# A change to a kernel

A Trainium2 kernel in raw Bass. Each change is traced through the code before it is run; then its result is given, and at the end why.

## The inputs

From the reference program:

~~~python
kernel_name = 'mk_adj_ffn_d1_adj_r2_6c1e4a'
~~~

The reference program's inputs, by name, type and shape:

~~~text
x: float32 [2048, 512]
adj: float32 [2048, 2048]
L0_gnn_W_seq: float32 [512, 512]
L0_gnn_a1: float32 [32]
L0_gnn_a2: float32 [32]
L0_gnn_W_out: float32 [512, 512]
L0_gnn_b_out: float32 [512]
L0_ffn_g1: float32 [512]
L0_ffn_w_qkv: float32 [512, 1536]
L0_ffn_w_o: float32 [512, 512]
L0_ffn_g2: float32 [512]
L0_ffn_w_router: float32 [512, 8]
L0_ffn_w1: float32 [8, 512, 1024]
L0_ffn_w2: float32 [8, 1024, 512]
~~~

## The kernel

This version passes the check below. Parts that the changes do not touch are left out, as marked.

~~~python
from contextlib import ExitStack
import concourse.bass as bass
import numpy as np
from concourse import mybir
F32 = mybir.dt.float32
F32R = mybir.dt.float32r
BF16 = mybir.dt.bfloat16
I32 = mybir.dt.int32
U32 = mybir.dt.uint32
ALU = mybir.AluOpType
ACT = mybir.ActivationFunctionType
AX = mybir.AxisListType.X
ds = bass.ds
P = 128
N, D = 2048, 512
T = N // P
KD = D // P
H, DH = 16, 32
LN_EPS, RMS_EPS = 1e-5, 1e-6
ALPHA = 0.2
BANK = 512
# ... lines 22 to 29 left out
    def sb(self, name, shape, dt=F32):
        return self.ctx.enter_context(self.nc.sbuf_tensor(f"{self.name}_{name}", shape, dt))
# ... lines 32 to 35 left out
        self.eng, self.sem, self.n = eng, sem, 0
# ... lines 37 to 43 left out
def stage_sequence(nc, sem, keep, x, adj, w_seq, a1, a2):
    seq, adjT, s1, s2 = keep["seq"], keep["adjT"], keep["s1"], keep["s2"]
    with Stage(nc, "a") as st:
        X = keep["V"]
# ... lines 48 to 63 left out
        link, sd_ready, ve_ready = sem("a_link"), sem("a_sd_ready"), sem("a_ve_ready")
# ... lines 65 to 71 left out
        ident, ident_b = keep["ident"], keep["ident_b"]
        consts = keep["consts_ready"]
        with nc.Block() as block:
# ... lines 75 to 87 left out
            def _(pool):
# ... lines 89 to 91 left out
                for m in (ident, ident_b):
                    pool.affine_select(out=m[:, :], in_=m[:, :], compare_op=ALU.not_equal, fill=1.0,
                                       base=0, pattern=[[-1, P]], channel_multiplier=1).then_inc(consts, 1)
            @block.scalar
            def _(act):
# ... lines 97 to 102 left out
                def store(t):
                    act.wait_ge(turned[t % 2], t // 2 + 1)
                    act.activation(adjT[:, :, t * P:(t + 1) * P],
                                   ps_a[t % 2][:, :].rearrange("p (j q) -> p j q", q=P),
                                   ACT.Copy).then_inc(stored[t % 2], 1)
# ... lines 108 to 119 left out
            def _(dve):
# ... lines 121 to 132 left out
                for t in range(T):
                    dve.tensor_scalar(X[:, t, :], X[:, t, :], mv[:, t, 0:1], rstd[:, t:t + 1],
                                      ALU.subtract, ALU.mult).then_inc(xn_ready, 1)
                dve.wait_ge(a_in, 32)
                for t in range(T):
# ... lines 138 to 145 left out
                    for n in range(2):
                        dve.tensor_tensor(prod[n][:, :, :], sv, arow[n][:, None, :].to_broadcast([P, H, DH]),
                                          ALU.mult).then_inc(prod_done, 1)
                    for n, s in enumerate((s1, s2)):
                        dve.wait_ge(prod_done, 4 * t + n + 1)
                        dve.tensor_reduce(s[:, t, :], prod[n][:, :, :], AX, ALU.add).then_inc(prod_done, 1)
                    dve.wait_ge(prod_done, 4 * t + 4)
            @block.tensor
            def _(pe):
# ... lines 155 to 164 left out
                def turn(t):
# ... lines 166 to 192 left out
def stage_factors(nc, sem, keep, uac_dram):
    s1, s2, ident = keep["s1"], keep["s2"], keep["ident"]
    fB, fD, bias, Dp = (keep[n] for n in ("B", "D", "bias", "Dp"))
    with Stage(nc, "f") as st:
# ... lines 197 to 200 left out
        M = st.sb("M", [P, H])
# ... lines 202 to 207 left out
        link, pm_ready, pmT, dg_ready, M_full = (sem("f_" + n) for n in ("link", "pm", "pmT", "dg", "M"))
        sv_ready, u_ready, ac_ready, d_ready, exp_done, turned, rows_ready, rows_out = (
            sem("f_" + n) for n in ("sv", "u", "ac", "d", "exp", "turned", "rows", "out"))
        with nc.Block() as block:
            @block.vector
            def _(dve):
                lk = Link(dve, link)
                lk(dve.memset(ones[:, :], 1.0))
                dve.tensor_reduce(pm[:, :], s2[:, :, :].rearrange("p t h -> p h t"), AX, ALU.max).then_inc(pm_ready, 1)
                dve.wait_ge(pmT, 1)
                lk(dve.tensor_reduce(gm[:, :], p0[0:H, 0:P], AX, ALU.max))
                dve.tensor_scalar(dg[:, :], ident[0:H, 0:H], gm[:, :], None, ALU.mult).then_inc(dg_ready, 1)
# ... lines 220 to 222 left out
                dve.sem_inc(sv_ready, 1)
# ... lines 224 to 226 left out
                dve.sem_inc(u_ready, 1)
# ... lines 228 to 230 left out
                dve.sem_inc(ac_ready, 1)
# ... lines 232 to 241 left out
            def _(act):
# ... lines 243 to 246 left out
                act.activation(uac[:, 1:3, :, :], uac[:, 1:3, :, :], ACT.Exp).then_inc(exp_done, 1)
            @block.tensor
            def _(pe):
                pe.wait_ge(pm_ready, 1)
                pe.transpose(p0[0:H, 0:P], pm[:, :], ident[:, :]).then_inc(pmT, 1)
                pe.wait_ge(link, 1)
# ... lines 253 to 255 left out
                for n in range(6):
                    if n == 0:
                        pe.wait_ge(u_ready, 1)
                    if n == 2:
                        pe.wait_ge(exp_done, 1)
# ... lines 261 to 271 left out
def stage_masks(nc, sem, keep, uac_dram, near_dram):
# ... lines 273 to 275 left out
    with Stage(nc, "m") as st:
# ... lines 277 to 280 left out
        R = work[:, :].rearrange("p (t c) -> p t c", t=T)
        U = work[:, 0:2 * BANK].rearrange("p (n i) -> p n i", n=2)
        S = [st.sb(f"S{i}", [P, T, SPLITS, C], BF16) for i in range(2)]
# ... lines 284 to 295 left out
        setup, link = sem("m_setup"), sem("m_link")
# ... lines 297 to 308 left out
        with nc.Block() as block:
            @block.gpsimd
            def _(pool):
                pool.memset(pick[:, :, :], 1.0).then_inc(setup, 1)
                pool.memset(pick3[:, :], 0.0).then_inc(setup, 1)
                pool.memset(dscale[:, :], 0.0).then_inc(setup, 1)
                for r in range(2):
                    pool.memset(den[r][:, :, :], 0.0).then_inc(setup, 1)
                pool.wait_ge(setup, 5)
                pool.affine_select(out=pick[:, :, :], in_=pick[:, :, :], compare_op=ALU.is_ge, fill=0.0, base=0,
                                   pattern=[[-TILE, 4], [0, TILE]], channel_multiplier=1).then_inc(setup, 1)
                for s in range(SPLITS):
                    pool.affine_select(out=pick3[:, :], in_=pick3[:, :], compare_op=ALU.not_equal, fill=1.0,
                                       base=-H * s, pattern=[[-1, H]], channel_multiplier=1).then_inc(setup, 1)
                    pool.wait_ge(setup, 7 + s)
                pool.affine_select(out=pick[:, :, :], in_=pick[:, :, :], compare_op=ALU.is_ge, fill=0.0, base=5,
                                   pattern=[[TILE, 4], [0, TILE]], channel_multiplier=-1).then_inc(setup, 1)
            @block.sync
            def _(sp):
                def row(n, h):
                    return uac_dram[n, h:h + 1, :]
                def load_u(h):
# ... lines 331 to 334 left out
                    sp.dma_start(ub[h % 2][:, :], row(0, h).to_broadcast([P, N])).then_inc(u_in[h % 2], 16)
                def load_scales(h):
                    if h >= 1:
                        sp.wait_ge(h_ready, h)
                    else:
                        sp.wait_ge(setup, 10)
# ... lines 341 to 353 left out
                def store(h):
                    sp.wait_ge(h_ready, h + 1)
                    for c in range(4):
                        sp.dma_start(hT[TILE * (h % 4):TILE * (h % 4 + 1), h // 4, c * BANK:(c + 1) * BANK],
                                     U[c * TILE:(c + 1) * TILE, 0, :]).then_inc(h_sent, 16)
# ... lines 359 to 381 left out
            def _(dve):
# ... lines 383 to 396 left out
                def negate(h):
# ... lines 398 to 400 left out
                    dve.tensor_scalar(den[r][:, :, SPLITS:2 * SPLITS], S[r][:, :, :, 2 * DH + 1], -1.0, None,
                                      ALU.mult).then_inc(s_ready[r], 1)
# ... lines 403 to 416 left out
                def take(h):
# ... lines 418 to 421 left out
                    dve.tensor_tensor(dsum[:, :], dn[h % 2][:, :], dscale[:, :], ALU.mult).then_inc(dsum_ready, 1)
                    lk(dve.tensor_tensor(U[:, :, :], bd[h % 2][:, :].rearrange("p (n i) -> p n i", n=2),
                                         scale[:, :, :], ALU.mult))
                    dve.sem_inc(taken[h % 2], 1)
                    lk(dve.tensor_tensor(U[:, 0, :], U[:, 0, :], U[:, 1, :], ALU.add))
                def divide(h):
# ... lines 428 to 430 left out
                    dve.tensor_tensor(U[:, 0, :], U[:, 0, :], rec[:, :], ALU.mult).then_inc(h_ready, 1)
# ... lines 432 to 434 left out
                def near_scale(c):
# ... lines 436 to 438 left out
                    cut = slice(c * BANK, (c + 1) * BANK)
                    dve.tensor_tensor(crow[0:H, cut], crow[0:H, cut], gbank[c][0:H, :], ALU.mult).then_inc(near_ready, 1)
# ... lines 441 to 447 left out
                dve.wait_ge(setup, 10)
# ... lines 449 to 471 left out
            def _(pe):
# ... lines 473 to 480 left out
                def spread(out, lhs, rhs, c, **flags):
# ... lines 482 to 486 left out
                pe.wait_ge(setup, 10)
# ... lines 488 to 491 left out
                for h in range(H):
# ... lines 493 to 499 left out
                    for j in range(T):
                        n = h * T + j
                        first, last = j == 0, j == T - 1
# ... lines 503 to 521 left out
                    pe.sem_inc(full[r], 1)
                total(H - 1)
def stage_gnn_output(nc, sem, keep, x, w_out, b_out, g1, xe_dram):
    hT, X1, xgT, mv, rstd, ident = (keep[n] for n in ("hT", "X1", "xgT", "mv", "rstd", "ident"))
    with Stage(nc, "o") as st:
# ... lines 527 to 540 left out
        link, full, low_ready, exp_ready, x1_ready = (sem("o_" + n) for n in ("link", "full", "low", "exp", "x1"))
        ve_ready, sd_ready, y_ready, ms_ready, xg_ready, t_full, t_ready = (
            sem("o_" + n) for n in ("ve", "sd", "y", "ms", "xg", "tf", "tr"))
        with nc.Block() as block:
# ... lines 545 to 579 left out
            def _(dve):
                lk = Link(dve, link)
# ... lines 582 to 601 left out
                dve.sem_inc(ve_ready, 1)
                dve.wait_ge(sd_ready, 1)
                root_of_inverse(dve, lk, rstd, sd, ve)
                for t in range(T):
                    dve.tensor_scalar(Y[:, t, :], X1[:, t, :], mv[:, t, 0:1], rstd[:, t:t + 1],
                                      ALU.subtract, ALU.mult).then_inc(y_ready, 1)
                dve.wait_ge(ms_ready, T)
                lk(dve.tensor_scalar(ve[:, :], ms[:, :], 1.0 / D, RMS_EPS, ALU.mult, ALU.add))
                dve.sem_inc(ve_ready, 1)
                dve.wait_ge(sd_ready, 2)
                root_of_inverse(dve, lk, rms, sd, ve)
                for t in range(T):
                    dve.scalar_tensor_tensor(Y[:, t, :], Y[:, t, :], rms[:, t:t + 1], grow[:, :],
                                             ALU.mult, ALU.mult).then_inc(xg_ready, 1)
            @block.tensor
            def _(pe):
# ... lines 618 to 628 left out
                for t in range(T):
# ... lines 630 to 632 left out
                    for k in range(KD):
                        mm = pe.transpose(ps_t[t % 2][:, k * P:(k + 1) * P], Y[:, t, k * P:(k + 1) * P], ident[:, :])
                    mm.then_inc(t_full, 1)
EXPERTS, FFN, TOP, CAP = 8, 1024, 2, 640
ROWS = 3 * DH
NC = N // BANK
def stage_qkv(nc, sem, keep, w_qkv, cos, sin, parts_dram):
    xgT, V = keep["xgT"], keep["V"]
    with Stage(nc, "q") as st:
        W = st.sb("w", [P, KD, 3 * D])
        C, S = st.sb("cos", [P, N]), st.sb("sin", [P, N])
        raw = [st.sb(f"raw{i}", [P, BANK]) for i in range(2)]
        swap = [st.sb(f"swap{i}", [P, BANK]) for i in range(2)]
        turn = [st.sb(f"turn{i}", [P, BANK]) for i in range(2)]
# ... lines 647 to 651 left out
        link, full, v_done, raw_ready, cos_done, parts_ready = (
            sem("q_" + n) for n in ("link", "full", "v", "raw", "cosd", "parts"))
        sent = [sem(f"q_sent{i}") for i in range(2)]
        jobs = [(m, g, c) for m in range(2) for g in range(KD) for c in range(NC)]
        with nc.Block() as block:
            @block.sync
            def _(sp):
# ... lines 659 to 663 left out
                for n, (m, g, c) in enumerate(jobs):
                    sp.wait_ge(parts_ready, n + 1)
                    for z, part in enumerate((hi, lo)):
                        sp.dma_start(parts_dram[2 * m + z, g * P:(g + 1) * P, c * BANK:(c + 1) * BANK],
                                     part[n % 2][:, :].bitcast(F32)).then_inc(sent[n % 2], 16)
# ... lines 669 to 671 left out
            def _(pe):
# ... lines 673 to 680 left out
                for n, (m, g, c) in enumerate(jobs):
# ... lines 682 to 698 left out
                    act.wait_ge(full, T + n + 1)
                    if n >= 2:
                        act.wait_ge(cos_done, n - 1)
                        act.wait_ge(parts_ready, n - 1)
                    act.activation(raw[n % 2][:, :], ps[n % 4][:, :], ACT.Copy).then_inc(raw_ready, 1)
            @block.gpsimd
            def _(pool):
                pool.wait_ge(t_in, 32)
                for n, (m, g, c) in enumerate(jobs):
                    pool.wait_ge(raw_ready, n + 1)
                    if n >= 2:
                        pool.wait_ge(parts_ready, n - 1)
                    pool.tensor_tensor(turn[n % 2][:, :], raw[n % 2][:, :], C[:, c * BANK:(c + 1) * BANK],
                                       ALU.mult).then_inc(cos_done, 1)
            @block.vector
            def _(dve):
                lk = Link(dve, link)
                dve.wait_ge(t_in, 32)
                for n, (m, g, c) in enumerate(jobs):
                    r = n % 2
                    dve.wait_ge(raw_ready, n + 1)
                    lk(dve.stream_shuffle(swap[r][:, :], raw[r][:, :], [d ^ 1 for d in range(32)]))
                    lk(dve.tensor_tensor(swap[r][:, :], swap[r][:, :], S[:, c * BANK:(c + 1) * BANK], ALU.mult))
                    dve.wait_ge(cos_done, n + 1)
                    lk(dve.tensor_tensor(swap[r][:, :], swap[r][:, :], turn[r][:, :], ALU.add))
                    if n >= 2:
                        dve.wait_ge(sent[r], 32 * (n // 2))
                    lk(dve.tensor_copy(hi[r][:, :], swap[r][:, :]))
                    dve.tensor_tensor(lo[r][:, :], swap[r][:, :], hi[r][:, :].bitcast(F32), ALU.subtract).then_inc(parts_ready, 1)
def stage_attention(nc, sem, keep, parts_dram, o_dram):
    V, ident, ident_b = keep["V"], keep["ident"], keep["ident_b"]
    SCALE = float(DH) ** -0.5
    BIG = -1e30
    STEPS = []
    for c in range(NC):
# ... lines 734 to 748 stand in the diff
        Q = [[st.sb(f"Q{r}{hh}", [P, N], F32R) for hh in range(2)] for r in range(2)]
        K = [[st.sb(f"K{r}{hh}", [P, N], F32R) for hh in range(2)] for r in range(2)]
        v = [st.sb(f"v{r}", [P, T, 2, DH]) for r in range(2)]
        E = [[st.sb(f"E{s}{hh}", [P, 2, BANK]) for hh in range(2)] for s in range(2)]
# ... lines 753 to 764 stand in the diff
        v_free = [sem(f"t_v_free{r}") for r in range(2)]
# ... lines 766 to 808 stand in the diff
                main(LAST, 0, (LAST, 1))
                main(LAST, 1, None)
                for i in range(2):
                    sp.wait_ge(o_sent[i], 32 + 32 * (H // 2) * NC // 2)
            @block.gpsimd
            def _(pool):
                pool.memset(triq[:, :], 0.0).then_inc(setup, 1)
                pool.memset(trik[:, 0:P], BIG).then_inc(setup, 1)
                pool.memset(trik[:, P:2 * P], 0.0).then_inc(setup, 1)
                pool.memset(ones[:, :], 1.0).then_inc(setup, 1)
                pool.wait_ge(setup, 8)
                pool.affine_select(out=triq[:, :], in_=triq[:, :], compare_op=ALU.is_ge, fill=BIG,
                                   base=0, pattern=[[-1, P]], channel_multiplier=1).then_inc(setup, 1)
                pool.affine_select(out=trik[:, P:2 * P], in_=trik[:, P:2 * P], compare_op=ALU.is_ge, fill=BIG,
                                   base=0, pattern=[[1, P]], channel_multiplier=-1).then_inc(setup, 1)
                for r in range(2):
                    pool.sem_inc(v_free[r], 1)
                with pool.Fori(0, H // 4) as j:
                    for r in range(2):
                        pool.wait_ge(v_free[r], j + 1)
                        col = (j * 4 + 2 * r) * DH
                        pool.tensor_copy(v[r][:, :, :, :].rearrange("p t h d -> p t (h d)"),
                                         V[:, :, ds(col, 2 * DH)]).then_inc(v_in[r], 1)
            @block.scalar
            def _(act):
                for hh in range(2):
                    act.sem_inc(exp_done[hh], 1)
                def main(j, r):
                    base = j * (2 * NS) + r * NS
                    for s, (c, kt, off, w) in enumerate(STEPS):
                        for hh in range(2):
                            act.wait_ge(s_full[hh], base + s + 1)
                            act.wait_ge(pv_done, base + s + 1)
                            act.activation(E[s % 2][hh][:, :, 0:w],
                                           ps_s[hh][:, :].rearrange("p (b n) -> p b n", b=2)[:, :, 0:w],
                                           ACT.Exp, scale=SCALE).then_inc(exp_done[hh], 1)
                with act.Fori(0, H // 4) as j:
                    for r in range(2):
                        main(j, r)
            @block.vector
            def _(dve):
                lk = Link(dve, link)
                for r in range(2):
# ... lines 852 to 858 stand in the diff
                def copy(j, r, c):
                    i = c % 2
# ... lines 861 to 894 stand in the diff
                    main(j, 1, (j + 1, 0))
                lk.restart()
                main(LAST, 0, (LAST, 1))
                main(LAST, 1, None)
# ... lines 899 to 923 stand in the diff
                    for b in range(2):
                        o = b * BANK
                        mm = pe.matmul(ps_s[hh][:, o:o + w], K[r][hh][0:K1, (kt + b) * P:(kt + b + 1) * P],
                                       Q[r][hh][0:K1, q0:q0 + w], start=True, stop=not diag)
                        if diag and b == 0:
                            mm = pe.matmul(ps_s[hh][:, o:o + P], ident_b[:, :], trik[:, P:2 * P], start=False, stop=True)
                        if diag and b == 1:
                            mm = pe.matmul(ps_s[hh][:, o:o + 2 * P], ident_b[:, :], trik[:, :], start=False, stop=True)
                    mm.then_inc(s_full[hh], 1)
# ... lines 933 to 944 stand in the diff
                            mm = pe.matmul(ps_o[c % 2][g:g + DH, off:off + w], lhs, E[s % 2][hh][:, b, 0:w],
                                           start=(kt + b == 0), stop=(kt + b == 4 * c + 3))
# ... lines 947 to 977 stand in the diff
                    main(j, 0, (j, 1))
                    main(j, 1, (j + 1, 0))
                main(LAST, 0, (LAST, 1))
                main(LAST, 1, None)
def stage_router(nc, sem, keep, w_o, g2, w_router, o_dram, rec_dram, res_dram):
    X1, Z, mv, rstd, prob, ident = (keep[n] for n in ("X1", "Z", "mv", "rstd", "prob", "ident"))
    with Stage(nc, "r") as st:
        W, Wr = st.sb("w", [P, KD, D]), st.sb("wr", [P, KD, EXPERTS])
        oT = st.sb("oT", [P, KD, N])
        share = st.sb("share", [P, H * N // P])
        by = [st.sb(f"by{c}", [P, KD, BANK]) for c in range(2)]
        grow = st.sb("grow", [P, D])
        y0 = [st.sb(f"y0{i}", [P, D]) for i in range(2)]
        square = st.sb("square", [P, D])
        zT = [st.sb(f"zT{i}", [P, KD, P]) for i in range(2)]
        ms, ve, sd, rms = (st.sb(n, [P, T]) for n in ("ms", "ve", "sd", "rms"))
        lg = st.sb("lg", [P, T, EXPERTS])
        top, total = st.sb("top", [P, T, 1]), st.sb("total", [P, T, 1])
        ps = [st.ps(f"p{i}", [P, BANK]) for i in range(4)]
        ps_t = [st.ps(f"t{i}", [P, BANK]) for i in range(2)]
        ps_l = st.ps("l", [P, BANK])
        o_in = [sem(f"r_o_in{c}") for c in range(NC)]
        by_in = [sem(f"r_by_in{c}") for c in range(2)]
        den_in, share_ready, share_out, o_ready = (sem("r_" + n) for n in ("den_in", "share", "share_out", "o_ready"))
        w_in, link, full, y_ready, ms_ready, ve_ready, sd_ready, z_ready, zT_full, zT_ready = (
            sem("r_" + n) for n in ("w_in", "link", "full", "y", "ms", "ve", "sd", "z", "zTf", "zTr"))
        lg_full, res_ready, res_out, shifted, exp_done = (sem("r_" + n) for n in ("lg", "res", "res_out", "shift", "exp"))
        with nc.Block() as block:
            @block.sync
            def _(sp):
                ov = o_dram.rearrange("(h d) n -> h d n", d=DH + 1)
                sp.dma_start(share[:, :], ov[:, DH, :].rearrange("h (b q) -> h b q", b=P // H)).then_inc(den_in, 16)
                ok = ov.rearrange("(k g) d n -> g d k n", k=KD)
                for c in range(NC):
                    for g in range(P // DH):
                        sp.dma_start(oT[g * DH:(g + 1) * DH, :, c * BANK:(c + 1) * BANK],
                                     ok[g, 0:DH, :, c * BANK:(c + 1) * BANK]).then_inc(o_in[c], 16)
# ... lines 1015 to 1023 left out
            def _(pool):
                pool.wait_ge(share_ready, 1)
                pool.dma_start(rec_dram.rearrange("h (b q) -> (h b) q", b=P // H), share[:, :]).then_inc(share_out, 16)
                pool.wait_ge(share_out, 16)
                rv = rec_dram.rearrange("(k g) n -> g k n", k=KD)
                for c in range(NC):
                    if c >= 2:
                        pool.wait_ge(o_ready, c - 1)
                    for g in range(P // DH):
                        pool.dma_start(by[c % 2][g * DH:(g + 1) * DH, :, :],
                                       rv[g, :, c * BANK:(c + 1) * BANK].partition_broadcast(DH)).then_inc(by_in[c % 2], 16)
# ... lines 1035 to 1038 left out
            def _(pe):
# ... lines 1040 to 1055 left out
                for t in range(T):
# ... lines 1057 to 1059 left out
                    for k in range(KD):
                        mm = pe.transpose(ps_t[t % 2][:, k * P:(k + 1) * P], Z[:, t, k * P:(k + 1) * P], ident[:, :])
# ... lines 1062 to 1066 left out
            def _(act):
# ... lines 1068 to 1081 left out
                act.activation(lg[:, :, :], lg[:, :, :], ACT.Exp).then_inc(exp_done, 1)
            @block.vector
            def _(dve):
                lk = Link(dve, link)
                dve.wait_ge(den_in, 16)
                dve.reciprocal(share[:, :], share[:, :]).then_inc(share_ready, 1)
                for t in range(T):
                    if t % 4 == 0:
                        c = t // 4
                        dve.wait_ge(o_in[c], 16 * (P // DH))
                        dve.wait_ge(by_in[c % 2], 16 * (P // DH) * (c // 2 + 1))
                        part = oT[:, :, c * BANK:(c + 1) * BANK]
                        dve.tensor_tensor(part, part, by[c % 2][:, :, :], ALU.mult).then_inc(o_ready, 1)
                    lk(dve.tensor_scalar(y0[t % 2][:, :], X1[:, t, :], mv[:, t, 0:1], rstd[:, t:t + 1],
                                         ALU.subtract, ALU.mult))
# ... lines 1097 to 1099 left out
                lk(dve.tensor_scalar(ve[:, :], ms[:, :], 1.0 / D, RMS_EPS, ALU.mult, ALU.add))
                dve.sem_inc(ve_ready, 1)
# ... lines 1102 to 1104 left out
                for t in range(T):
                    dve.wait_ge(res_ready, t + 1)
                    dve.scalar_tensor_tensor(Z[:, t, :], Z[:, t, :], rms[:, t:t + 1], grow[:, :],
                                             ALU.mult, ALU.mult).then_inc(z_ready, 1)
                dve.wait_ge(lg_full, T)
                pl = ps_l[:, 0:T * EXPERTS].rearrange("p (t e) -> p t e", e=EXPERTS)
                lk(dve.tensor_reduce(top[:, :, :], pl, AX, ALU.max))
                lk(dve.tensor_tensor(lg[:, :, :], pl, top[:, :, :].to_broadcast([P, T, EXPERTS]), ALU.subtract))
                dve.sem_inc(shifted, 1)
                dve.wait_ge(exp_done, 1)
                lk(dve.tensor_reduce(total[:, :, :], lg[:, :, :], AX, ALU.add))
                lk(dve.reciprocal(total[:, :, :], total[:, :, :]))
                lk(dve.tensor_tensor(prob[:, :, :], lg[:, :, :], total[:, :, :].to_broadcast([P, T, EXPERTS]), ALU.mult))
FAR = 1 << 20
def stage_slots(nc, sem, keep, xe_dram):
    Z, prob, gate, place = (keep[n] for n in ("Z", "prob", "gate", "place"))
    E = EXPERTS
    with Stage(nc, "s") as st:
# ... lines 1123 to 1128 left out
        more = st.sb("more", [P, E], I32)
        room = st.sb("room", [P, E])
        first = st.sb("first", [P, E])
        onesb, before = st.sb("onesb", [P, P], BF16), st.sb("before", [P, P], BF16)
# ... lines 1133 to 1135 left out
        index = st.sb("index", [P, 2, T], U32)
        ps_c = st.ps("c", [P, BANK])
        ps_p = st.ps("p", [P, BANK])
        setup, link, hit_ready, counted, kept_ready, placed, index_ready, scattered = (
            sem("s_" + n) for n in ("setup", "link", "hit", "counted", "kept", "placed", "index", "scattered"))
        BITS = list(range(29, -1, -1))
        flat = lambda a: a[:, :, :].rearrange("p t e -> p (t e)")
        with nc.Block() as block:
            @block.gpsimd
            def _(pool):
                pool.memset(lower[:, :, :], 1.0).then_inc(setup, 1)
                pool.memset(onesb[:, :], 1.0).then_inc(setup, 1)
                pool.memset(before[:, :], 1.0).then_inc(setup, 1)
                for e in range(E):
                    pool.memset(first[:, e:e + 1], float(e * CAP)).then_inc(setup, 1)
                pool.wait_ge(setup, 3 + E)
                pool.affine_select(out=lower[:, :, :], in_=lower[:, :, :], compare_op=ALU.is_gt, fill=0.0,
                                   base=0, pattern=[[1, E], [-1, E]], channel_multiplier=0).then_inc(setup, 1)
                pool.affine_select(out=before[:, :], in_=before[:, :], compare_op=ALU.is_gt, fill=0.0,
                                   base=0, pattern=[[1, P]], channel_multiplier=-1).then_inc(setup, 1)
                for c in range(TOP):
                    pool.wait_ge(index_ready, c + 1)
                    for t in range(T):
                        pool.indirect_dma_start(out=xe_dram, out_offset=bass.IndirectOffsetOnAxis(ap=index[:, c, t:t + 1], axis=0),
# ... lines 1160 to 1163 left out
            def _(dve):
                lk = Link(dve, link)
                dve.wait_ge(setup, 5 + E)
                mine = prob[:, :, :, None].to_broadcast([P, T, E, E])
                other = prob[:, :, None, :].to_broadcast([P, T, E, E])
                dve.tensor_tensor(above[:, :, :, :], other, mine, ALU.is_gt)
                lk(dve.tensor_tensor(equal[:, :, :, :], other, mine, ALU.is_equal))
                lk(dve.tensor_tensor(equal[:, :, :, :], equal[:, :, :, :],
                                     lower[:, None, :, :].to_broadcast([P, T, E, E]), ALU.mult))
                lk(dve.tensor_tensor(above[:, :, :, :], above[:, :, :, :], equal[:, :, :, :], ALU.add))
                lk(dve.tensor_reduce(rank[:, :, :], above[:, :, :, :], AX, ALU.add))
                lk(dve.tensor_scalar(sel[:, :, :], rank[:, :, :], TOP - 0.5, None, ALU.is_lt))
                lk(dve.tensor_tensor(G[:, :, :], prob[:, :, :], sel[:, :, :], ALU.mult))
                lk(dve.memset(thr[:, :], 0))
                for n, bit in enumerate(BITS):
# ... lines 1179 to 1182 left out
                    lk(dve.tensor_reduce(room[:, :], ps_c[:, 0:T * E].rearrange("p (t e) -> p e t", e=E), AX, ALU.add))
                    lk(dve.tensor_scalar(more[:, :], room[:, :], CAP - 0.5, None, ALU.is_gt))
                    lk(dve.copy_predicated(thr[:, :], more[:, :], cand[:, :]))
# ... lines 1186 to 1189 left out
                dve.sem_inc(hit_ready, 1)
                lk(dve.tensor_tensor(tie[:, :, :], tie[:, :, :], sel[:, :, :], ALU.mult))
                lk(dve.tensor_copy(keptb[:, :, :], tie[:, :, :]))
                dve.sem_inc(kept_ready, 1)
                dve.wait_ge(counted, len(BITS) + 1)
                lk(dve.tensor_reduce(room[:, :], ps_c[:, 0:T * E].rearrange("p (t e) -> p e t", e=E), AX, ALU.add))
# ... lines 1196 to 1202 left out
                dve.sem_inc(kept_ready, 1)
# ... lines 1204 to 1206 left out
                for c in range(TOP):
# ... lines 1208 to 1218 left out
                    dve.sem_inc(index_ready, 1)
            @block.tensor
            def _(pe):
                pe.wait_ge(setup, 5 + E)
# ... lines 1223 to 1235 left out
HC = CAP // 2
def stage_experts(nc, sem, keep, w1, w2, xe_dram, ye_dram):
    ident = keep["ident"]
    with Stage(nc, "e") as st:
# ... lines 1240 to 1260 left out
        with nc.Block() as block:
            @block.sync
            def _(sp):
                def load(e, first=False):
                    if not first:
                        sp.wait_ge(w1_ready, e * 4)
                    sp.dma_start(w1r[:, :, :], w1[ds(e, 1), :, :].rearrange("e (k p) f -> p (e k) f", p=P)).then_inc(w1_in, 16)
                    if not first:
                        sp.wait_ge(x_full, e * ST)
                    sp.dma_start(xe[:, :, :], xe_dram[ds(e * CAP, CAP), :].rearrange("(s p) d -> p s d", p=P)).then_inc(xe_in, 16)
                    if not first:
                        sp.wait_ge(w2_ready, e * 4)
                    sp.dma_start(w2r[:, :, :], w2[ds(e, 1), :, :].rearrange("e (f p) d -> p (e f) d", p=P)).then_inc(w2_in, 16)
# ... lines 1274 to 1277 left out
            def _(pool):
                with pool.Fori(0, EXPERTS) as e:
                    for s in range(ST):
                        pool.wait_ge(y_ready, e * ST + s + 1)
                        pool.dma_start(ye_dram[ds(e * CAP + s * P, P), :], ye[s % 2][:, :]).then_inc(y_sent[s % 2], 16)
                        pool.wait_ge(y_sent[s % 2], e * (16 * (3 if s % 2 == 0 else 2)) + 16 * (s // 2 + 1))
            def split_plan(eng, which, e, n, high):
                raw, parts, cut, arrived, used, hs, rs = (
                    (w1r, w1s, w1c, w1_in, w1_used, w1_high, w1_ready) if which == 1 else
                    (w2r, w2s, w2c, w2_in, w2_used, w2_high, w2_ready))
                if high:
# ... lines 1289 to 1291 left out
                    eng.activation(cut(parts[0], n), cut(raw, n), ACT.Copy).then_inc(hs, 1)
# ... lines 1293 to 1318 left out
            def _(dve):
                def inputs(e):
                    for n in range(4):
                        split_plan(dve, 1, e, n, False)
                    for s in range(ST):
                        dve.wait_ge(x_high, e * ST + s + 1)
                        cut = xT[0][:, :, s * P:(s + 1) * P]
# ... lines 1326 to 1328 left out
                def hidden(e):
                    for n in range(HN):
# ... lines 1331 to 1334 left out
                        cut = slice(half * HC, (half + 1) * HC)
                        dve.scalar_tensor_tensor(hT[1][:, f, cut], ps_h[n % 4][:, 0:HC], 0.0,
                                                 hT[0][:, f, cut].bitcast(F32), ALU.max, ALU.subtract).then_inc(h_ready, 1)
# ... lines 1338 to 1356 left out
            def _(pe):
                pe.sem_inc(w1_used, 1)
                pe.sem_inc(w2_used, 1)
                def turn(e, first=False):
# ... lines 1361 to 1369 left out
                def hidden(e, first=False):
# ... lines 1371 to 1388 left out
                    pe.sem_inc(w1_used, 1)
                def outputs(e, first=False):
# ... lines 1391 to 1405 left out
                    pe.sem_inc(w2_used, 1)
# ... lines 1407 to 1416 left out
def stage_combine(nc, sem, keep, res_dram, ye_dram, out):
    gate, place = keep["gate"], keep["place"]
    R = 4
    with Stage(nc, "c") as st:
        base = st.sb("base", [P, T, D])
        part = [[st.sb(f"part{i}{c}", [P, D]) for c in range(TOP)] for i in range(R)]
        base_in = [sem(f"c_base_in{i}") for i in range(4)]
        got = [sem(f"c_got{i}") for i in range(R)]
        link, used, done, sent = (sem("c_" + n) for n in ("link", "used", "done", "sent"))
        rv = res_dram.rearrange("(t p) d -> p t d", p=P)
        ov = out.rearrange("(t p) d -> p t d", p=P)
        with nc.Block() as block:
            @block.sync
            def _(sp):
                for c in range(4):
                    sp.dma_start(base[:, 4 * c:4 * c + 4, :], rv[:, 4 * c:4 * c + 4, :]).then_inc(base_in[c], 16)
                for t in range(0, T, 2):
                    sp.wait_ge(done, t + 2)
                    sp.dma_start(ov[:, t:t + 2, :], base[:, t:t + 2, :]).then_inc(sent, 16)
# ... lines 1436 to 1446 left out
            def _(dve):
                lk = Link(dve, link)
                for t in range(T):
# ... lines 1450 to 1455 left out
                    dve.sem_inc(used, 1)
                    dve.sem_inc(done, 1)
# ... lines 1458 to 1464 left out
def program(nc, ins, outs, scratch, upto=99):
    sems = {}
    ctx = ExitStack()
    with ctx:
        def sem(name):
            if name not in sems:
                sems[name] = nc.alloc_semaphore(name=name)
            return sems[name]
        def recycle():
            nc.clear_and_free_semaphores(list(sems.values()))
# ... lines 1475 to 1478 left out
            keep["ident"], keep["ident_b"] = whole.sb("ident", [P, P]), whole.sb("ident_b", [P, P], BF16)
# ... lines 1480 to 1529 left out
~~~

## The check

Each version is built for the chip and then run in the instruction-level simulator with its race detector on. The run must end, and the outputs must be finite and agree with the reference within bounds. A version can fail by a data race, a semaphore race, a deadlock, NaN or inf, wrong values, a read of memory that it has not written, or a refusal by the build. The simulator fills memory that was never written with NaN and refuses most reads of bytes that still belong to an earlier tile.

## Change 1, to the kernel above

~~~diff
--- before.py
+++ after.py
@@ -734,15 +734,41 @@
         STEPS += [(c, kt, 0, BANK) for kt in range(0, 4 * c, 2)]
         STEPS += [(c, 4 * c, 0, BANK), (c, 4 * c + 2, 2 * P, 2 * P)]
     NS = len(STEPS)
+    BEGIN = {c: min(s for s in range(NS) if STEPS[s][0] == c) for c in range(NC)}
     END = {c: max(s for s in range(NS) if STEPS[s][0] == c) for c in range(NC)}
-    PIECES = [(hh, t, ch, BANK if ch < t // 4 else (t % 4 + 1) * P)
-              for hh in range(2) for t in range(T) for ch in range(t // 4 + 1)]
-    NP = len(PIECES)
-    FROM, TO = 3, 16
-    share = [0] * NS
-    for p in range(NP):
-        share[FROM + p * (TO - FROM) // NP] += 1
-    GAPS = 4
+    def pieces(c):
+        return [(hh, t, ch, BANK if ch < t // 4 else (t % 4 + 1) * P)
+                for hh in range(2) for t in range(4 * c, 4 * c + 4) for ch in range(c + 1)]
+    ENTRIES, LATE = [], 2
+    for c in range(NC):
+        mine = [("piece", p) for p in pieces(c)]
+        if c:
+            mine.insert(LATE, ("turn", c - 1))
+        ENTRIES += mine
+    ENTRIES.append(("turn", NC - 1))
+    NE = len(ENTRIES)
+    LAST_OF = {c: max(i for i, (kind, p) in enumerate(ENTRIES) if kind == "piece" and p[1] // 4 == c) for c in range(NC)}
+    TURN = {c: ENTRIES.index(("turn", c)) for c in range(NC)}
+    ahead = LAST_OF[1] + 1 + 20 + 1
+    spread = [[0, 0, 0] for _ in range(NS)]
+    left = NE - ahead - 1
+    for s in range(9):
+        for g, n in enumerate((1, 1, 2)):
+            more = 1 if ENTRIES[ahead + sum(map(sum, spread))][0] == "turn" else 0
+            spread[s][g] = n + more
+    assert sum(map(sum, spread)) == left, (left, spread)
+    OWN = [list(x) for x in spread]
+    OWN[9][2] = 1
+    NEXT = [[0, 0, 0] for _ in range(NS)]
+    NEXT[9][2] = 2
+    NEXT[10] = [2, 2, 2]
+    at = 8
+    for s in range(11, NS):
+        for g, n in enumerate((1, 1, 2)):
+            more = 1 if any(e[0] == "turn" for e in ENTRIES[at:at + n]) else 0
+            NEXT[s][g] = n + more
+            at += n + more
+    assert at == ahead, (at, ahead)
     K1 = ROWS + 1
     OUT = DH + 1
     with Stage(nc, "t") as st:
@@ -753,12 +779,13 @@
         ones = st.sb("ones", [P, DH])
         triq, trik = st.sb("triq", [P, P], BF16), st.sb("trik", [P, 2 * P], BF16)
         rm = st.sb("rm", [P, 2, T, NC])
-        m = st.sb("m", [P, 2 * T])
-        mT = st.sb("mT", [2 * T, P], F32R)
+        m = st.sb("m", [P, 2, 4])
+        mT = st.sb("mT", [8, P], F32R)
         out = [st.sb(f"out{i}", [P, BANK]) for i in range(2)]
         ps_s = [st.ps(f"s{hh}", [P, 2 * BANK]) for hh in range(2)]
         ps_o = [st.ps(f"o{i}", [P, BANK]) for i in range(2)]
         ps_m = [st.ps(f"m{i}", [P, BANK]) for i in range(2)]
+        first_in = [sem(f"t_first_in{c}") for c in range(NC)]
         stack_in = [sem(f"t_stack_in{r}") for r in range(2)]
         stack_free = [sem(f"t_stack_free{r}") for r in range(2)]
         v_in = [sem(f"t_v_in{r}") for r in range(2)]
@@ -766,43 +793,57 @@
         m_in = [sem(f"t_m_in{r}") for r in range(2)]
         s_full = [sem(f"t_s_full{hh}") for hh in range(2)]
         exp_done = [sem(f"t_exp{hh}") for hh in range(2)]
-        pv_done, o_copied, piece_full, piece_read, m_ready, mT_full, mT_ready, setup, link = (
-            sem("t_" + n) for n in ("pv", "o_copied", "pf", "pr", "m_ready", "mTf", "mTr", "setup", "link"))
+        pv_done, o_copied, entry_full, entry_read, m_ready, mT_ready, setup, link = (
+            sem("t_" + n) for n in ("pv", "o_copied", "ef", "er", "m_ready", "mTr", "setup", "link"))
         o_sent = [sem(f"t_o_sent{i}") for i in range(2)]
         LAST = H // 4 - 1
         with nc.Block() as block:
             @block.sync
             def _(sp):
-                def load(j, r):
+                def stacks(j, r):
                     for hh in range(2):
                         row = (j * 4 + 2 * r + hh) * DH
                         for dst, order in ((Q[r][hh], (0, 0, 1)), (K[r][hh], (2, 3, 2))):
                             for b, part in enumerate(order):
-                                sp.dma_start(dst[b * DH:(b + 1) * DH, :].bitcast(F32),
-                                             parts_dram[part, ds(row, DH), :]).then_inc(stack_in[r], 16)
+                                yield dst[b * DH:(b + 1) * DH, :].bitcast(F32), parts_dram[part, ds(row, DH), :]
+                def load(j, r):
+                    for dst, src in stacks(j, r):
+                        sp.dma_start(dst, src).then_inc(stack_in[r], 16)
+                def load_first():
+                    for c in range(NC):
+                        for dst, src in stacks(0, 0):
+                            cut = slice(c * BANK, (c + 1) * BANK)
+                            sp.dma_start(dst[:, cut], src[:, cut]).then_inc(first_in[c], 16)
                 def store(j, r, c):
                     sp.wait_ge(o_copied, j * 2 * NC + r * NC + c + 3)
                     for hh in range(2):
                         row = (j * 4 + 2 * r + hh) * OUT
                         sp.dma_start(o_dram[ds(row, OUT), c * BANK:(c + 1) * BANK],
                                      out[c % 2][64 * hh:64 * hh + OUT, :]).then_inc(o_sent[c % 2], 16)
-                def maxima(j, r):
-                    sp.wait_ge(mT_ready, j * 2 + r + 1)
+                def maxima(j, r, c):
+                    sp.wait_ge(mT_ready, j * (2 * NC) + r * NC + c + 1)
                     for hh in range(2):
-                        sp.dma_start(Q[r][hh][ROWS:K1, :].bitcast(F32).rearrange("p (t q) -> p t q", t=T),
-                                     mT[hh * T:(hh + 1) * T, :].bitcast(F32)).then_inc(m_in[r], 16)
+                        sp.dma_start(Q[r][hh][ROWS:K1, c * BANK:(c + 1) * BANK].bitcast(F32)
+                                     .rearrange("p (t q) -> p t q", t=4),
+                                     mT[4 * hh:4 * hh + 4, :].bitcast(F32)).then_inc(m_in[r], 16)
                 def main(j, r, following):
-                    for c in range(NC):
-                        if c == NC - 1:
-                            if following is not None:
-                                maxima(*following)
-                            if j is not LAST:
-                                sp.wait_ge(stack_free[r], j + 1)
-                                load(j + 1, r)
-                        store(j, r, c)
-                load(0, 0)
+                    maxima(j, r, 2)
+                    store(j, r, 0)
+                    store(j, r, 1)
+                    maxima(j, r, 3)
+                    if following is not None:
+                        maxima(*following, 0)
+                    store(j, r, 2)
+                    if following is not None:
+                        maxima(*following, 1)
+                    if j is not LAST:
+                        sp.wait_ge(stack_free[r], j + 1)
+                        load(j + 1, r)
+                    store(j, r, 3)
+                load_first()
+                maxima(0, 0, 0)
+                maxima(0, 0, 1)
                 load(0, 1)
-                maxima(0, 0)
                 with sp.Fori(0, LAST) as j:
                     main(j, 0, (j, 1))
                     main(j, 1, (j + 1, 0))
@@ -852,7 +893,7 @@
                     for hh in range(2):
                         dve.memset(K[r][hh][ROWS:K1, :].bitcast(F32), 1.0).then_inc(setup, 1)
                 lk(dve.memset(rm[:, :, :, :], -3e38))
-                dve.sem_inc(piece_read, 2)
+                dve.sem_inc(entry_read, 2)
                 dve.sem_inc(o_copied, 2)
                 for i in range(2):
                     dve.sem_inc(o_sent[i], 32)
@@ -861,34 +902,44 @@
                     dve.wait_ge(pv_done, j * (2 * NS) + r * NS + END[c] + 3)
                     dve.wait_ge(o_sent[i], j * (32 * NC) + r * (16 * NC) + (c // 2) * 32 + 32)
                     dve.tensor_copy(out[i][:, :], ps_o[i][:, :]).then_inc(o_copied, 1)
-                def piece(j, r, p):
-                    hh, t, ch, w = PIECES[p]
-                    dve.wait_ge(piece_full, j * (2 * NP) + r * NP + p + 1)
-                    dve.tensor_reduce(rm[:, hh, t, ch:ch + 1], ps_m[p % 2][:, 0:w], AX, ALU.max).then_inc(piece_read, 1)
-                def maxima(j, r, first=False):
-                    dve.wait_ge(piece_read, j * (2 * NP) + r * NP + NP + 2)
-                    lk(dve.tensor_reduce(m[:, :], rm[:, :, :, :].rearrange("p h t c -> p (h t) c"), AX, ALU.max))
-                    lk(dve.tensor_scalar(m[:, :], m[:, :], -1.0, None, ALU.mult))
-                    dve.sem_inc(m_ready, 1)
-                    dve.wait_ge(mT_full, j * 2 + r + 1)
-                    if not first:
-                        dve.wait_ge(m_in[1 - r], (j * 32 + 32) if r else (j * 32))
-                    lk(dve.tensor_copy(mT[:, :], ps_m[0][0:2 * T, 0:P]))
-                    dve.sem_inc(mT_ready, 1)
+                def entry(j, r, i, first=False):
+                    kind, what = ENTRIES[i]
+                    dve.wait_ge(entry_full, j * (2 * NE) + r * NE + i + 1)
+                    if kind == "turn":
+                        c = what
+                        if c >= 1:
+                            dve.wait_ge(m_in[r], j * (32 * NC) + 32 * c)
+                        elif r == 1:
+                            dve.wait_ge(m_in[0], j * (32 * NC) + 32 * NC)
+                        elif not first:
+                            dve.wait_ge(m_in[1], j * (32 * NC))
+                        lk(dve.tensor_copy(mT[:, :], ps_m[i % 2][0:8, 0:P]))
+                        dve.sem_inc(mT_ready, 1)
+                        dve.sem_inc(entry_read, 1)
+                        return
+                    hh, t, ch, w = what
+                    dve.tensor_reduce(rm[:, hh, t, ch:ch + 1], ps_m[i % 2][:, 0:w], AX, ALU.max).then_inc(entry_read, 1)
+                    c = t // 4
+                    if i == LAST_OF[c]:
+                        dve.wait_ge(entry_read, j * (2 * NE) + r * NE + i + 3)
+                        lk(dve.tensor_reduce(m[:, :, :], rm[:, :, 4 * c:4 * c + 4, 0:c + 1], AX, ALU.max))
+                        lk(dve.tensor_scalar(m[:, :, :], m[:, :, :], -1.0, None, ALU.mult))
+                        dve.sem_inc(m_ready, 1)
                 def main(j, r, following):
-                    p = 0
+                    own, coming = ahead, 0
                     for s, (c, kt, off, w) in enumerate(STEPS):
-                        if following is not None:
-                            for _ in range(share[s]):
-                                piece(*following, p)
-                                p += 1
-                            if s == TO:
-                                maxima(*following)
-                        if s == END[c]:
-                            copy(j, r, c)
-                for p in range(NP):
-                    piece(0, 0, p)
-                maxima(0, 0, first=True)
+                        for g in range(3):
+                            if g == 2 and s == END[c]:
+                                copy(j, r, c)
+                            for _ in range(OWN[s][g]):
+                                entry(j, r, own)
+                                own += 1
+                            if following is not None:
+                                for _ in range(NEXT[s][g]):
+                                    entry(*following, coming)
+                                    coming += 1
+                for i in range(ahead):
+                    entry(0, 0, i, first=True)
                 with dve.Fori(0, LAST) as j:
                     lk.restart()
                     main(j, 0, (j, 1))
@@ -899,25 +950,31 @@
             @block.tensor
             def _(pe):
                 pe.sem_inc(pv_done, 2)
-                def piece(j, r, p):
-                    hh, t, ch, w = PIECES[p]
-                    if p == 0:
-                        pe.wait_ge(stack_in[r], j * 192 + 192)
-                    pe.wait_ge(piece_read, j * (2 * NP) + r * NP + p + 1)
+                def entry(j, r, i, first=False):
+                    kind, what = ENTRIES[i]
+                    if kind == "turn":
+                        pe.wait_ge(m_ready, j * (2 * NC) + r * NC + what + 1)
+                        pe.wait_ge(entry_read, j * (2 * NE) + r * NE + i + 1)
+                        pe.transpose(ps_m[i % 2][0:8, 0:P], m[:, :, :].rearrange("p h t -> p (h t)"),
+                                     ident[:, :]).then_inc(entry_full, 1)
+                        return
+                    hh, t, ch, w = what
+                    if first and i == (0 if t < 4 else LAST_OF[t // 4 - 1] + 1):
+                        pe.wait_ge(first_in[t // 4], 192)
+                    if not first and i == 0:
+                        pe.wait_ge(stack_in[r], j * 192 + (192 if r else 0))
+                    pe.wait_ge(entry_read, j * (2 * NE) + r * NE + i + 1)
                     diag = ch == t // 4
-                    mm = pe.matmul(ps_m[p % 2][:, 0:w], Q[r][hh][0:ROWS, t * P:(t + 1) * P],
+                    mm = pe.matmul(ps_m[i % 2][:, 0:w], Q[r][hh][0:ROWS, t * P:(t + 1) * P],
                                    K[r][hh][0:ROWS, ch * BANK:ch * BANK + w], start=True, stop=not diag)
                     if diag:
-                        mm = pe.matmul(ps_m[p % 2][:, w - P:w], ident_b[:, :], triq[:, :], start=False, stop=True)
-                    mm.then_inc(piece_full, 1)
-                def maxima(j, r):
-                    pe.wait_ge(m_ready, j * 2 + r + 1)
-                    pe.transpose(ps_m[0][0:2 * T, 0:P], m[:, :], ident[:, :]).then_inc(mT_full, 1)
+                        mm = pe.matmul(ps_m[i % 2][:, w - P:w], ident_b[:, :], triq[:, :], start=False, stop=True)
+                    mm.then_inc(entry_full, 1)
                 def scores(j, r, s, hh):
                     c, kt, off, w = STEPS[s]
                     base = j * (2 * NS) + r * NS
-                    if s == 0 and hh == 0:
-                        pe.wait_ge(m_in[r], j * 32 + 32)
+                    if s == BEGIN[c] and hh == 0:
+                        pe.wait_ge(m_in[r], j * (32 * NC) + 32 * (c + 1))
                     pe.wait_ge(exp_done[hh], base + s + 1)
                     q0 = c * BANK + off
                     diag = kt >= 4 * c
@@ -933,12 +990,13 @@
                 def values(j, r, s, b):
                     c, kt, off, w = STEPS[s]
                     base = j * (2 * NS) + r * NS
-                    if s == 0:
+                    if s == 0 and b == 0:
                         pe.wait_ge(v_in[r], j + 1)
                     if kt + b == 0:
                         pe.wait_ge(o_copied, j * (2 * NC) + r * NC + c + 1)
-                    for hh in range(2):
-                        pe.wait_ge(exp_done[hh], base + s + 2)
+                    if b == 0:
+                        for hh in range(2):
+                            pe.wait_ge(exp_done[hh], base + s + 2)
                     for hh in range(2):
                         for z, lhs in enumerate((v[r][:, kt + b, hh, :], ones[:, :])):
                             g = 64 * hh + DH * z
@@ -947,31 +1005,32 @@
                     if b == 1:
                         mm.then_inc(pv_done, 1)
                 def main(j, r, following):
-                    p = 0
+                    own, coming = ahead, 0
                     for s in range(NS):
                         if s == NS - 1:
                             for hh in range(2):
                                 pe.wait_ge(s_full[hh], j * (2 * NS) + r * NS + NS)
                             pe.sem_inc(stack_free[r], 1)
-                        n = share[s] if following is not None else 0
-                        for gap in range(GAPS):
-                            if gap >= 2:
-                                values(j, r, s, gap - 2)
-                            elif s + 1 < NS:
-                                scores(j, r, s + 1, gap)
-                            elif following is not None:
-                                scores(*following, 0, gap)
-                            for _ in range((n + gap) // GAPS):
-                                piece(*following, p)
-                                p += 1
-                        if following is not None and s == TO:
-                            maxima(*following)
+                        for g in range(3):
+                            if g < 2 and s + 1 < NS:
+                                scores(j, r, s + 1, g)
+                            elif g < 2 and following is not None:
+                                scores(*following, 0, g)
+                            if g == 2:
+                                for b in range(2):
+                                    values(j, r, s, b)
+                            for _ in range(OWN[s][g]):
+                                entry(j, r, own)
+                                own += 1
+                            if following is not None:
+                                for _ in range(NEXT[s][g]):
+                                    entry(*following, coming)
+                                    coming += 1
                     pe.wait_ge(pv_done, j * (2 * NS) + r * NS + NS + 2)
                     pe.sem_inc(v_free[r], 1)
                 pe.wait_ge(setup, 10)
-                for p in range(NP):
-                    piece(0, 0, p)
-                maxima(0, 0)
+                for i in range(ahead):
+                    entry(0, 0, i, first=True)
                 for hh in range(2):
                     scores(0, 0, 0, hh)
                 with pe.Fori(0, LAST) as j:
~~~

### Trace

1. The hunks in order.
- Planning: `PIECES`, `share`, `GAPS` become `ENTRIES`, `ahead`, `OWN`, `NEXT`, `BEGIN`.
- Buffers: `m` is now [P,2,4] and `mT` is [8,P]. There are four new semaphores `first_in[c]`; `piece_full`/`piece_read` become `entry_full`/`entry_read`, and `mT_full` goes.
- Sync queue: `load(0,0)` becomes `load_first()`, cut by columns into four groups. `maxima` is done per column chunk c, and `main` is reordered.
- Vector: `entry` replaces `piece` and `maxima`, and `main` has three groups per step.
- Tensor: the same `entry` with waits on `first_in` and `stack_in`. `scores` waits on `m_in` at each `BEGIN[c]`, and `values` keeps its waits on b == 0.

2. Planning by hand. `STEPS` has 2, 4, 6 and 8 steps for c = 0..3, so NS = 20, BEGIN = 0, 2, 6, 12 and END = 1, 5, 11, 19. Pieces number 8, 16, 24 and 32; with four turns NE = 84. The c = 0 pieces are 0–7. Entries 8 and 9 are pieces, 10 is turn 0, and 11–24 are pieces. Then 25–26, turn 1 at 27, 28–49. Then 50–51, turn 2 at 52, 53–82, turn 3 at 83. LAST_OF = 7, 24, 49, 82.

`ahead` = 24+1+20+1 = 46 and `left` = 37. The spread gives steps 0 and 1 entries 46–54, with the third group of step 1 starting at 52, a turn, so it takes 3. Seven more steps of 4 reach 83. The total is 37 and the first assertion holds. `OWN[9][2]` takes entry 83.

`NEXT` takes 0–7 at steps 9 and 10. Step 11 runs 8–12 (turn 0 included), steps 12–14 reach 25, step 15 runs 25–29 with turn 1, and steps 16–19 end at 46. The second assertion holds.

3. Do the two engines walk the entries in one order? Both loops use `own` from `ahead`, then `coming`, in each group. At step 9 group 2, entry 83 precedes next entries 0 and 1. NE is even, so bank `i % 2` alternates across heads. The tensor side waits `entry_read >= base + i + 1` with a seed of 2, which means entry i−2 has been read. No bank of `ps_m` is written while it is being read.

4. Buffer `m`. It is written at LAST_OF[c] after `entry_read >= ... + i + 3`, that is, after the last reduce itself. Turn c reads it, and Vector waits on that turn's `entry_full` before reaching LAST_OF[c+1]; for example turn 0 is entry 10 and the next write is at 24. `rm[:, :, 4c:4c+4, 0:c+1]` is fully written by the pieces of c, and reduces [P,2,4,c+1] to [P,2,4]. The transpose of [P,8] gives [8,P], row 4·hh + t, which matches `mT[4 * hh:4 * hh + 4, :]`.

5. Buffer `mT` has one copy. Before overwriting it, turn c ≥ 1 waits `m_in[r] >= 128j + 32c`, which is every earlier chunk of this head. Turn 0 with r = 1 waits `m_in[0] >= 128j + 128`; with r = 0 in the next iteration it waits `m_in[1] >= 128(j+1)`. A later chunk's DMAs are issued only after `mT_ready`, which follows that wait, so no increments of two chunks mix in a count. `scores` waits `32*(c+1)` at `BEGIN[c]`, covering both hh transfers.

6. Could the sync queue block? In `main` it does maxima 2 (turn 2 at step 1), store 0 (copy at step 1), store 1 (step 5), maxima 3 (turn 3 at step 9), next maxima 0 (step 11), store 2 (step 11), next maxima 1 (step 15), then `stack_free` at step 19, the load and store 3. Tensor needs chunk 2 when it issues scores for step 6 during step 5, and chunk 3 during step 11; both turns are earlier. Vector's `copy` at END waits for `values` of that step, which Tensor issues before that group's entries. No cycle appears.

7. Stack loads of the steady state. `load(0,1)` brings `stack_in[1]` to 192, and entry (0,1,0) waits 192. `load_first` does not touch `stack_in[0]`, so `load(1,0)` brings it to 192, and entry (1,0,0) waits `1*192 + 0`. These agree. Reuse of `Q[r]` and its row 96 follows `stack_free[r]`, waited on the sync queue before the load and before the later `maxima` there.

8. First head's stacks. `load_first` issues, for each c, twelve DMAs of columns c·512 to (c+1)·512 into Q and K, incrementing `first_in[c]` by 192 in total. Who waits? Only this line:
`if first and i == (0 if t < 4 else LAST_OF[t // 4 - 1] + 1): pe.wait_ge(first_in[t // 4], 192)`.
It fires for i = 0 (c = 0), i = 8 (c = 1), i = 25 (c = 2), and would fire at i = 50 for c = 3. The prelude is `for i in range(ahead): entry(0, 0, i, first=True)`, thus i = 0..45. Entry 50 is issued from `main`, as `entry(j, r, own)` with `first=False`. So `first_in[3]` is waited on nowhere.

9. Does something else order it? With `first=False` the only stack wait is at i == 0, and entry 50 has none. At step 1 group 0 of `main(0,0)` Tensor issues entry 50: hh = 0, t = 12, ch = 0, reading `Q[0][0][0:96, 1536:1664]`. The diagonal-chunk pieces also read K columns from 1536. Its only wait is `entry_read >= 51`. No other printed wait covers group 3: Vector waits on `m_in`, `entry_full`, `o_sent` and others, never on `first_in`.

An indirect path would be that Tensor waited `m_in[0] >= 32`, whose DMAs were issued later on the same sync queue. The Trainium skill, on DMA, states that completion is not FIFO per issuing engine and that a later DMA's completion says nothing of an earlier one spread on other engines. The `maxima` transfers have a leading size-1 dimension and 4 rows, and use few engines; the 32-row group-3 loads use up to 16. So that wait does not prove that columns 1536–2047 have landed whole. The write by DMA and the read by Tensor are unordered.

10. Remaining places. PSUM holds 4 + 2 + 2 banks, unchanged. Operands keep their kinds: the fp32 transpose with `ident`, and the copy from PSUM into `mT`. `Link`'s body is left out; it is used as before, with `restart` at loop heads.

11. Weighing. The counts, banks and turn ordering close, and nothing in the build appears refused. The missing wait on `first_in[3]` leaves Q and K columns 1536–2047 of the first head read with no ordering against their DMAs. In time the data would probably have landed, so values would likely be right; a race detector should report the pair. The remaining doubt is whether the detector counts one queue's DMAs as ordered. The forecast is a data race.

Verdict before the run: it fails with a data race (chance of passing: 17 in 100).

### Result

The version failed with a data race.

~~~text
RaceCondition: Single-core race (core 0)
READ(t_Q00) without proper synchronization with prior op WRITE(t_Q00) that updates t_first_in3 to 16, but this READ only waited on t_first_in3 >= 0 since its last clear or decrement (1 increments before that are not counted). The prior op is SDMA packets on HWDGE queue of SP (qSPDynamicHW) engines 0,1,2,3,4,5,6,7,8,9,10,11,12,13,14,15 (#394 on engine 0).
Prior Instruction I-15567 :  SP DMACopy out=[dt.float32@t_Q00_set+1536:[[2048, 32], [1, 512]]] in=[dt.float32@scratch_parts_set+1536:[[2048, 32], [1, 512]]] queue=qSPDynamicHW mode=Copy oob_is_err=True cce_op=AluOpType.bypass single_packet=False ant_dge_precooked=True  update:S[t_first_in3]+=16
Current Instruction I-17781 :  PE Matmult wait:S[t_er]>=R[PE_tmp_17778] out=[dt.float32@t_m0_set:[[512, 128], [1, 512]]] in=[dt.float32r@t_K00_set:[[2048, 96], [1, 512]], dt.float32r@t_Q00_set+1536:[[2048, 96], [1, 128]]] start_tensor_calc=True stop_tensor_calc=True tile_size=(128, 128) tile_position=(0, 0)  update:S[t_ef]++1
~~~

## Trying a fix

Steps 8 and 9 found it: I-15567 is the chunk-3 DMA of `load_first`, and I-17781 is entry 50's matmul, with no counted wait on `t_first_in3`. Tensor needs `first_in[3]` at 192 before its loop; waiting there once covers every later reader of that chunk.

~~~diff
--- before.py
+++ after.py
@@ -1032,4 +1032,5 @@
                 for i in range(ahead):
                     entry(0, 0, i, first=True)
+                pe.wait_ge(first_in[3], 192)
                 for hh in range(2):
                     scores(0, 0, 0, hh)
~~~

Twelve DMAs of 16 make 192, so the wait is reachable and orders all Q and K pieces of chunk 3 before entry 50 and the later scores. It also puts `load(1, 0)` behind those writes through `stack_free`. The Sync queue issues these loads before its first `maxima` wait, so no cycle arises. The remaining risk is a second fault in the `m_in` counts or the `mT` reuse that this race hid; the recount of both closes. Chance of passing: 89 in 100.

The patched version passed the check.

The run confirms that one wait on `first_in[3]` closes the race and that no second fault of the check stood behind it; the patched version was not run on a chip. The patch cures the fault and keeps the split load. It orders slightly more than the fault needs: `scores(0, 0, 0, hh)` and the work up to entry 50 now also wait for chunk 3, though only entry 50 and later readers need it. The wait could also stand after those scores, before the loop.

## Why change 1 failed

The deciding rule is the Trainium skill's DMA page: only the full increment means that the data landed, and completion is not FIFO per issuing engine. The `maxima` DMAs that Tensor waits for use few engines, so their completion does not prove that an earlier load spread over 16 engines has landed whole.

Before the change, `pe.wait_ge(stack_in[r], j * 192 + 192)` at `p == 0` covered the whole stacks. A chip could read stale Q or K; how often was not measured.

The trace in hindsight. Steps 8 and 9 decided it, and both hold.

Step 11's doubt, whether the detector orders one queue's DMAs, is settled for this pair: neither the shared queue nor the later `m_in` waits counted as order. The report lists engines 0 to 15 for the write, as step 9 expected of the 32-row load.

To carry over. When a load is split into parts with one semaphore each, and the wait depends on a flag and an index, check that the flagged loop reaches the index of every part. Here the loop stopped at 45 and the last part's wait sat at 50.
